# A change to a kernel

A Trainium2 kernel in raw Bass. Each change is traced through the code before it is run; then its result is given, and at the end why.

## The inputs

The reference program's inputs, by name, type and shape:

~~~text
L0_attn_x: float32 [2, 2048, 256]
L0_attn_Wq: float32 [256, 256]
L0_attn_bq: float32 [256]
L0_attn_Wk: float32 [256, 256]
L0_attn_bk: float32 [256]
L0_attn_Wv: float32 [256, 256]
L0_attn_bv: float32 [256]
L0_attn_Wo: float32 [256, 256]
L0_attn_bo: float32 [256]
L0_ffn_wqkv: float32 [2, 256, 1536]
L0_ffn_q_scale: float32 [2, 64]
L0_ffn_k_scale: float32 [2, 64]
L0_ffn_wo: float32 [2, 512, 256]
L0_ffn_ln_g: float32 [2, 256]
L0_ffn_ln_b: float32 [2, 256]
L0_ffn_w1: float32 [2, 256, 1364]
L0_ffn_b1: float32 [2, 1364]
L0_ffn_w2: float32 [2, 682, 256]
L0_ffn_b2: float32 [2, 256]
~~~

## The kernel

This version passes the check below. Parts that the changes do not touch are left out, as marked.

~~~python
from contextlib import ExitStack
import concourse.bass as bass
import numpy as np
from concourse import mybir
F32 = mybir.dt.float32
BF16 = mybir.dt.bfloat16
F32R = mybir.dt.float32r
ACT = mybir.ActivationFunctionType
ALU = mybir.AluOpType
AX = mybir.AxisListType
P = 128
B, T, C = 2, 2048, 256
NT = B * T // P
TB = T // P
# ... lines 15 to 18 left out
def identities(nc, block, ident, identb, made):
    @block.gpsimd
    def _(pool):
        nc.gpsimd.memset(ident[:], 0.0).then_inc(made, 1)
        pool.wait_ge(made, 1)
        nc.gpsimd.affine_select(out=ident[:], in_=ident[:], compare_op=ALU.not_equal, fill=1.0,
                                base=0, pattern=[[-1, P]], channel_multiplier=1).then_inc(made, 1)
        pool.wait_ge(made, 2)
        nc.gpsimd.tensor_copy(identb[:], ident[:]).then_inc(made, 1)
UNROLL = 4
class Step:
    def __init__(self, t, skipped, turn, tiles):
        self.t, self.skipped, self.turn = t, skipped, turn
        self.tiles = tiles
    def exists(self, d):
        return 0 <= self.t + self.skipped + d < self.tiles
    def layer(self, d):
        return (self.t + self.skipped + d) // NT
    def first(self, d):
        return self.turn is None and (self.t + self.skipped + d) % NT < 2
    def position(self, d):
        v = (self.t + self.skipped + d) % NT // 2
        return v if self.turn is None else v + UNROLL // 2 * self.turn
    def tile(self, d):
# ... lines 43 to 48 stand in the diff
    def on(self, sem, per_step, when=lambda step: True):
        self.sems[sem.name] = (sem, per_step, when)
        self.fallen[sem.name] = 0
        return sem
    def upto(self, sem, count):
        self.eng.wait_ge(sem, count - self.fallen[sem.name])
    def fall(self, steps):
        for sem, per_step, when in self.sems.values():
# ... lines 57 to 60 left out
def walk(waiter, segments, tiles):
    t, skipped = segments[0][0], 0
    for first, steps, turns in segments:
# ... lines 64 to 75 left out
GROUP = 4
QKV_LEAD = 4
def project_phase(nc, ins, x_sb, V1, qk_dram, ident, identb):
    with ExitStack() as ctx:
        sb = lambda n, s, d=F32: ctx.enter_context(nc.sbuf_tensor(n, s, d))
        ps = lambda n, s, d=F32: ctx.enter_context(nc.psum_tensor(n, s, d))
        sem = nc.alloc_semaphore
        HD = D1 // 2
# ... lines 84 to 88 left out
        cos_sb = sb("cos1_sb", [P, TB, HD])
        sin_sb = sb("sin1_sb", [P, TB, 2, HD])
# ... lines 91 to 94 left out
        minus_half = sb("minus_half0", [P, 1])
# ... lines 96 to 98 left out
        qk = sb("qk0", [P, 2, 2 * C])
        qk_cos = sb("qk_cos", [P, 2, 2 * C])
        qk_sin = sb("qk_sin", [P, 2, 2 * C])
        qk_rot = sb("qk_rot0", [P, 2, 2 * C])
# ... lines 103 to 112 left out
        stats_made, mv_made, var_made, rstd_made, nmr_made = (sem(f"{n}0_made") for n in ("stats", "mv", "var", "rstd", "nmr"))
        xn_made, xT_in_psum, xT_rounded, xT_split = sem("xn0_made"), sem("xT0_in_psum"), sem("xT0_rounded"), sem("xT0_split")
        proj_done, qk_copied, v_copied = sem("proj0_done"), sem("qk0_copied"), sem("v0_copied")
# ... lines 116 to 123 left out
        exists = lambda v: 0 <= v < NT
# ... lines 125 to 127 left out
        def _(sp):
# ... lines 129 to 131 left out
            for g in range(NT // GROUP):
                b, tokens = g * GROUP // TB, slice(g * GROUP % TB * P, (g * GROUP % TB + GROUP) * P)
                sp.wait_ge(qkT_split, GROUP * (g + 1))
                for part, tile in enumerate((hiT, loT)):
                    for c in range(4):
                        heads = slice(b * H1 + c % 2 * (H1 // 2), b * H1 + (c % 2 + 1) * (H1 // 2))
                        rows = qk_dram[c // 2, part, heads].rearrange("h d t -> (h d) t")
# ... lines 139 to 142 left out
        def _(dve):
            for t in steps:
# ... lines 145 to 178 left out
                if exists(t - 2):
                    v = t - 2
                    g, at = v // GROUP, v % GROUP
# ... lines 182 to 243 left out
        def _(act):
# ... lines 245 to 248 left out
            for t in steps:
                if exists(t + 1):
                    s = (t + 1) % 2
                    act.wait_ge(xT_in_psum, t + 2)
                    nc.scalar.copy(xT_hi[:, s], psT[:, s, 0:C]).then_inc(xT_rounded, 1)
                if exists(t + 2):
                    s = (t + 2) % 4
                    act.wait_ge(nmr_made, t + 3)
                    nc.scalar.activation(xn[:, s], x_sb[:, t + 2, :], ACT.Identity, bias=nmr[:, s:s + 1], scale=rstd[:, s:s + 1]).then_inc(xn_made, 1)
                if t == -2:
                    act.wait_ge(weights_loaded, 16)
                    nc.scalar.copy(w_hi[:], w_sb[:]).then_inc(w_rounded, 1)
                    act.wait_ge(bias_loaded, 16)
                    nc.scalar.copy(bias_hi[:], bias_sb[:]).then_inc(w_rounded, 1)
                if exists(t):
# ... lines 264 to 267 left out
                    nc.scalar.copy(qk[:, s], psQK[:, s]).then_inc(qk_copied, 1)
                    nc.scalar.copy(V1[:, b * H1:(b + 1) * H1, t % TB, :], psV[:, s, 0:C].rearrange("p (h d) -> p h d", h=H1)).then_inc(v_copied, 1)
                if exists(t - 2):
                    v = t - 2
                    g, at = v // GROUP, v % GROUP
# ... lines 273 to 275 left out
                    nc.scalar.copy(hiT[:, g % 2, :, at * P:(at + 1) * P], psR[:, v % 2].rearrange("p (c t) -> p c t", c=4)).then_inc(qkT_rounded, 1)
SPLIT_ROWS = 3 * D1
SCORE_ROWS = SPLIT_ROWS + 2
SECOND = P // 2
BLOCKS = T // 512
BANKS1 = 3
UNITS = 2
PROBS = 8
# ... lines 284 to 289 left out
def mask_and_shift(nc, pool, mask_sb, shift_sb):
    mask_made, shift_made = nc.alloc_semaphore("mask_made"), nc.alloc_semaphore("shift_made")
    nc.gpsimd.memset(shift_sb[:], 0.0).then_inc(shift_made, 1)
    pool.wait_ge(shift_made, 1)
    nc.gpsimd.affine_select(out=shift_sb[:, 0], in_=shift_sb[:, 0], compare_op=ALU.not_equal, fill=1.0,
                            base=1, pattern=[[-1, P]], channel_multiplier=1)
    nc.gpsimd.affine_select(out=shift_sb[:, 1], in_=shift_sb[:, 1], compare_op=ALU.not_equal, fill=1.0,
# ... lines 297 to 306 stand in the diff
        ps = lambda n, s, d=F32: ctx.enter_context(nc.psum_tensor(n, s, d))
        sem = nc.alloc_semaphore
        q_stack = sb("q_stack", [P, BODY, T], F32R)
        k_stack = sb("k_stack", [P, BODY, T], F32R)
        v_ones = sb("v_ones", [P, BODY, TB, VW])
        probs = sb("probs", [P, PROBS, 512])
# ... lines 313 to 322 left out
        for_max_loaded, for_scores_loaded, rows_loaded = ([sem(f"{name}_loaded{slot}") for slot in range(BODY)] for name in ("for_max", "for_scores", "rows"))
# ... lines 324 to 413 left out
        def _(pe):
# ... lines 415 to 423 left out
            def score_for_max(r, tile, block_of_keys, begun=None):
# ... lines 425 to 428 left out
                rows = slice(SECOND, SECOND + SPLIT_ROWS)
# ... lines 430 to 442 left out
            def score(r, s, j):
                item = BLOCKS * (TB * r + s) + j
# ... lines 445 to 468 left out
            def step(r, d, s, left, first=False):
# ... lines 470 to 499 left out
        def _(act):
# ... lines 501 to 510 left out
            def head(r, n, left):
                for d, s in steps():
# ... lines 513 to 515 left out
                    for j in range(BLOCKS):
                        if (d, s, j) == (0, ROWS_STEP, 3) and left >= 1:
                            place = [what[3] for what in aux_items(left)].index("rows")
# ... lines 519 to 527 left out
        def _(dve):
# ... lines 529 to 540 left out
            def write_output(r, n, unit):
                next_item()
                item = aux[:, unit, 0].rearrange("p (c j d) -> p c j d", c=4, j=4)
# ... lines 544 to 566 left out
def output_phase(nc, ins, x_sb, QO, ident, x1_dram, load_weights):
    with ExitStack() as ctx:
        sb = lambda n, s, d=F32: ctx.enter_context(nc.sbuf_tensor(n, s, d))
        ps = lambda n, s, d=F32: ctx.enter_context(nc.psum_tensor(n, s, d))
        sem = nc.alloc_semaphore
# ... lines 572 to 580 left out
        minus_half = sb("minus_half2", [P, 1])
# ... lines 582 to 588 left out
        stats_made, mv_made, var_made, rstd_made, nmr_made = ([sem(f"{x}2{j}_made") for j in range(2)] for x in ("stats", "mv", "var", "rstd", "nmr"))
# ... lines 590 to 635 left out
        def _(act):
# ... lines 637 to 640 left out
            for st in walk(w, OUT_SEGMENTS, NT):
# ... lines 642 to 644 left out
                if st.exists(2):
                    b = (st.t + 2) % 2
                    nc.scalar.copy(o_tile[:, st.slot(2)].rearrange("p (h d) -> p h d", d=D1),
                                   QO[:, b * H1:(b + 1) * H1, st.position(2), :]).then_inc(o_made, 1)
# ... lines 649 to 655 left out
        def _(dve):
# ... lines 657 to 659 left out
            def minus_mean_rstd(j, v, s):
                w.upto(rstd_made[j], v + 1)
                nc.vector.scalar_tensor_tensor(nmr[:, j, s:s + 1], mv[:, j, s, 0:1], -1.0, rstd[:, j, s:s + 1], ALU.mult, ALU.mult).then_inc(nmr_made[j], 1)
            def statistics(j, v, s, src):
                nc.vector.bn_stats(stats[:, j, s, :], src).then_inc(stats_made[j], 1)
# ... lines 665 to 667 left out
            for st in walk(w, OUT_SEGMENTS, NT):
# ... lines 669 to 672 left out
                if st.exists(-3):
                    w.upto(y_normed_made, t - 2)
                    x1_tile = x1_sb[:, (t - 3) % 2, st.position(-3), :]
                    nc.vector.tensor_tensor(x1_tile, y_normed[:, st.slot(-3)], x_sb[:, st.tile(-3), :], ALU.add).then_inc(x1_written, 1)
# ... lines 677 to 686 left out
LAYERS = 2
SPLIT_STEPS = (-2, -1)
H2, D2 = 8, 64
INNER = H2 * D2
HID = 682
HW = HID // P
HR = P // 2
# ... lines 694 to 701 stand in the diff
         + [(f"PT{j}", 0, "act" if j % 2 == 0 else "dve", 4 + j) for j in range(4)]
         + [("q", 2, "act", 0), ("k", 2, "act", 1), ("v", 2, "act", 2), ("hT", -1, "act", 3), ("oT", 0, "act", 0)]
         + [(f"H{j}", -1, "act", 1 + j) for j in range(3)]
         + [(f"S{j}", 1, "dve", 4 + j) for j in range(4)]
# ... lines 706 to 708 left out
BANK_OF = {name: b for name, _, _, b in ITEMS}
# ... lines 710 to 712 left out
SEGMENTS = ((-2, 5, 0), (3, UNROLL, 6), (27, 8, 0), (35, UNROLL, 6), (59, 8, 0))
# ... lines 714 to 716 left out
    before = sum((turns - 1) * steps for first, steps, turns in SEGMENTS if turns and first < NT)
    return step.t + before + d - (LAYERS - 1) * NT
def item_counts():
    ready, freed, n = {}, {}, {"ready": {"act": 0, "dve": 0}, "freed": {"act": 0, "dve": 0}}
    t, skipped = SEGMENTS[0][0], 0
    for first, steps, turns in SEGMENTS:
        for _ in range(steps):
            step = Step(t, skipped, None, LAYERS * NT)
# ... lines 725 to 736 left out
class Weights:
    def __init__(self, nc, ctx):
        sb = lambda n, s, d=F32: ctx.enter_context(nc.sbuf_tensor(n, s, d))
        sem = nc.alloc_semaphore
# ... lines 741 to 755 left out
    def x1_places(self, free_space):
        places, at = [], 0
# ... lines 758 to 778 left out
def feed_forward_phase(nc, weights, x_sb, free_space, x1_dram, x1_places, mask_sb, shift_sb, ident, identb):
    with ExitStack() as ctx:
        sb = lambda n, s, d=F32: ctx.enter_context(nc.sbuf_tensor(n, s, d))
        sem = nc.alloc_semaphore
        wqkv_sb, wo_sb, w1_sb, w2_sb = weights.wqkv, weights.wo, weights.w1, weights.w2
        qks_sb, cos_sb, sin_sb, b2_sb = weights.qk_scale, weights.cos, weights.sin, weights.b2
# ... lines 785 to 795 left out
        in_free = buffers_in(free_space)
        after_split = [buffers_in(wqkv_sb[:, l].rearrange("p k n -> p (k n)")) for l in range(LAYERS)]
        zero_col = sb("zero_col", [P, 1])
        minus_half = sb("minus_half3", [P, 2 * H2])
# ... lines 800 to 802 left out
        wqkv_hi = sb("wqkv3_hi", [P, LAYERS, NC, 3 * INNER], F32R)
        wqkv_lo = sb("wqkv3_lo", [P, LAYERS, NC, 3 * INNER], F32R)
        squares = in_free(2, INNER)
        qk = in_free(2, INNER)
# ... lines 807 to 817 stand in the diff
        sums = sb("sums3", [P, 4, 2])
        rsums = sb("rsums3", [P, 4, 2])
        PT = after_split[1](4, 2, 2, P)
        oT = after_split[0](4, P)
        x_mid = in_free(4, C)
# ... lines 823 to 835 left out
        ps = [ctx.enter_context(nc.psum_tensor(f"bank{b}", [P, 512], F32)) for b in range(BANKS)]
        bank = lambda name: ps[BANK_OF[name]]
        for_act, for_dve = sem("items_for_act"), sem("items_for_dve")
        by_act, by_dve = sem("read_by_act"), sem("read_by_dve")
        ready_sem, freed_sem = {"act": for_act, "dve": for_dve}, {"act": by_act, "dve": by_dve}
        loaded_pe, loaded_act, loaded_dve, loaded_pool = weights.loaded_pe, weights.loaded_act, weights.loaded_dve, weights.loaded_pool
# ... lines 842 to 848 stand in the diff
        wqkv_rounded, wqkv_split, xT_rounded = sem("wqkv_rounded"), sem("wqkv_split"), sem("xT_rounded")
        fstats_made, fmv_made, fvar_made, frstd_made, fnmr_made = (sem(f"{x}_made") for x in ("fstats", "fmv", "fvar", "frstd", "fnmr"))
        first_layer_done, last_x_written = sem("first_layer_done"), sem("last_x_written")
        ready, freed = item_counts()
        block = ctx.enter_context(nc.Block())
        @block.sync
        def _(sp):
            sp.wait_ge(first_layer_done, 1)
            for tiles, place, loaded in x1_places[:-1]:
                sp.dma_start(place, x1_dram[:, tiles]).then_inc(loaded, 16)
        @block.gpsimd
# ... lines 860 to 872 stand in the diff
                    w.upto(hmv_made, t)
                    nc.gpsimd.tensor_scalar(var_eps[:], mv[:, 1:2], EPS, None, ALU.add).then_inc(var_made, 1)
                    w.upto(var_made, t)
                    nc.gpsimd.tensor_tensor(out=rstd[:], in0=var_eps[:], in1=minus_half[:, 0:1], op=ALU.pow).then_inc(hrstd_made, 1)
                    nc.gpsimd.tensor_tensor(out=x_sb[:, st.tile(-1), :], in0=x_mid[:, st.slot(-1)], in1=b2_sb[:, st.layer(-1)], op=ALU.add).then_inc(x_b2_made, 1)
                if last_layer(-2)(st):
                    n = nth_last(st, -2)
                    w.upto(fmv_made, n + 1)
                    nc.gpsimd.tensor_scalar(fvar_eps[:], fmv[:, st.slot(-2), 1:2], EPS, None, ALU.add).then_inc(fvar_made, 1)
                    w.upto(fvar_made, n + 1)
                    nc.gpsimd.tensor_tensor(out=frstd[:, st.slot(-2)], in0=fvar_eps[:], in1=minus_half[:, 0:1], op=ALU.pow).then_inc(frstd_made, 1)
# ... lines 884 to 899 stand in the diff
            w.on(by_act, len(FREES["act"])), w.on(by_dve, len(FREES["dve"]))
            w.on(x_staged, 1), w.on(rotary_done, 1)
            last_in_bank = {}
            pe.wait_ge(loaded_pe[0], 16 * 4)
            def read(name, v):
                w.upto(freed_sem[FREED_BY[name]], freed[name, v])
            def begin(name, v):
                before = last_in_bank.get(BANK_OF[name])
                if before:
                    read(*before)
                last_in_bank[BANK_OF[name]] = (name, v)
                return bank(name)
            def end(instruction, name):
                instruction.then_inc(ready_sem[READY_FOR[name]], 1)
            for st in walk(w, SEGMENTS, LAYERS * NT):
# ... lines 915 to 930 left out
                if st.exists(-1):
                    read("Y", t - 1)
                    out = begin("shift", t - 1)
                    last = nc.tensor.matmul(out[:, 0:P], shift_sb[:, 0], x_mid[:, st.slot(-1), P:C], start=True, stop=st.first(-1))
                    if not st.first(-1):
                        last = nc.tensor.matmul(out[:, 0:P], shift_sb[:, 1], x_mid[:, st.slot(-3), P:C], start=False, stop=True)
                    end(last, "shift")
                if st.exists(0):
                    for j in range(4):
# ... lines 940 to 946 stand in the diff
                    if st.turn is None and t == SPLIT_STEPS[1] + 1:
                        pe.wait_ge(wqkv_split, 6)
                    read("xT", t + 2)
                    L = st.layer(2)
                    for a, name in enumerate(("q", "k", "v")):
# ... lines 952 to 959 left out
                if st.exists(-1):
                    read("shift", t - 1)
                    out = begin("hT", t - 1)
                    for k in range(NC):
                        last = nc.tensor.transpose(out[:, k * P:(k + 1) * P], hn[:, k * P:(k + 1) * P], ident[:])
                    end(last, "hT")
                if st.exists(0):
# ... lines 967 to 979 stand in the diff
                    for j in range(3):
                        out = begin(f"H{j}", t - 1)
                        for i, chunk in enumerate((2 * j, 2 * j + 1, HW + 2 * j, HW + 2 * j + 1) if j < 2 else (HW - 1, 2 * HW, 2 * HW - 1)):
                            for k in range(NC):
                                last = nc.tensor.matmul(out[:, i * P:(i + 1) * P], w1_sb[:, st.layer(-1), k, chunk * P:(chunk + 1) * P], hT[:, k],
                                                        start=(k == 0), stop=(k == NC - 1))
                        end(last, f"H{j}")
# ... lines 987 to 1001 stand in the diff
                    for c in range(4):
                        last = nc.tensor.matmul(out[:, 0:C], oT[:, c], wo_sb[:, st.layer(0), c], start=(c == 0), stop=(c == 3))
                    end(last, "Y")
                if st.exists(-1):
# ... lines 1006 to 1008 left out
                    for c in range(HC):
                        rows = slice(0, P if c < HW else HR)
# ... lines 1011 to 1013 left out
        def _(act):
# ... lines 1015 to 1019 left out
            def item(name, v):
                w.upto(for_act, ready[name, v])
                return bank(name)
            def round_wqkv(layer):
                act.wait_ge(loaded_pe[layer], 16 * 4)
                for a in range(3):
                    columns = slice(a * INNER, (a + 1) * INNER)
                    nc.scalar.copy(wqkv_hi[:, layer, :, columns], wqkv_sb[:, layer, :, columns]).then_inc(wqkv_rounded, 1)
            for st in walk(w, SEGMENTS, LAYERS * NT):
# ... lines 1029 to 1031 left out
                if st.exists(2):
                    src = item("xT", t + 2)
                    s = st.slot(2, 2)
                    nc.scalar.copy(xT_hi[:, s, P:P + 1], zero_col[:] if st.first(2) else carry_hi[:, st.slot(0)])
                    nc.scalar.copy(xT_hi[:, s, 0:P], src[:, 0:P])
                    nc.scalar.copy(carry_hi[:, st.slot(2)], src[:, C - 1:C])
                    nc.scalar.copy(xT_hi[:, s, P + 1:], src[:, P:C - 1]).then_inc(xT_rounded, 1)
                if st.exists(1):
# ... lines 1040 to 1054 stand in the diff
                    for k in range(NC):
                        last = nc.scalar.activation(hT[:, k], src[:, k * P:(k + 1) * P], ACT.Identity,
                                                    bias=lnb_sb[:, st.layer(-1), k:k + 1], scale=lng_sb[:, st.layer(-1), k:k + 1])
                    last.then_inc(by_act, 1)
                if st.exists(0):
                    src = item("oT", t)
                    nc.scalar.copy(oT[:].rearrange("p c t -> p (c t)"), src[:]).then_inc(by_act, 1)
                if st.exists(2):
                    src = item("v", t + 2)
                    nc.scalar.copy(v_sb[:, st.slot(2)], src[:]).then_inc(by_act, 1)
# ... lines 1065 to 1070 left out
                if st.exists(-1):
                    for j in range(3):
                        src = item(f"H{j}", t - 1)
                        for i in range(2):
                            chunk = 2 * j + i
                            if chunk < HW:
                                last = nc.scalar.activation(gate[:, chunk], src[:, (2 + i) * P:(3 + i) * P], ACT.Gelu,
                                                            bias=b1_sb[:, st.layer(-1), HW + chunk:HW + chunk + 1])
                            else:
                                last = nc.scalar.activation(gate[0:HR, chunk], src[HR:P, P:2 * P], ACT.Gelu, bias=b1_sb[HR:P, st.layer(-1), 2 * HW:])
                        last.then_inc(gate_made, 1)
# ... lines 1082 to 1091 stand in the diff
        def _(dve):
# ... lines 1093 to 1105 stand in the diff
                return bank(name)
            def split_wqkv(layer):
                for a in range(3):
                    dve.wait_ge(wqkv_rounded, 3 * layer + a + 1)
                    columns = slice(a * INNER, (a + 1) * INNER)
                    nc.vector.tensor_tensor(wqkv_lo[:, layer, :, columns], wqkv_sb[:, layer, :, columns],
                                            wqkv_hi[:, layer, :, columns], ALU.subtract).then_inc(wqkv_split, 1)
            def hidden(st, j):
                t = st.t
                w.upto(gate_made, 3 * (t - 1) + j + 1)
                for i in range(2):
                    chunk = 2 * j + i
                    rows, column = (slice(0, P), chunk) if chunk < HW else (slice(0, HR), 2 * HW)
                    last = nc.vector.scalar_tensor_tensor(act_T[rows, chunk], bank(f"H{j}")[rows, i * P:(i + 1) * P],
                                                          b1_dve[rows, st.layer(-1), column:column + 1], gate[rows, chunk], ALU.add, ALU.mult)
                last.then_inc(by_dve, 1)
            for st in walk(w, SEGMENTS, LAYERS * NT):
# ... lines 1123 to 1125 left out
                if st.exists(2):
                    w.upto(xT_rounded, t + 3)
                    src, s = item("xT", t + 2), st.slot(2, 2)
# ... lines 1129 to 1131 left out
                    nc.vector.tensor_tensor(xT_lo[:, s, P + 1:], src[:, P:C - 1], xT_hi[:, s, P + 1:], ALU.subtract).then_inc(by_dve, 1)
                if st.exists(-1):
# ... lines 1134 to 1137 left out
                    nc.vector.bn_stats(stats[:, 1], up[:, 0:P]).then_inc(hstats_made, 1)
                    w.upto(hstats_made, t)
                    nc.vector.bn_aggr(mv[:], stats[:]).then_inc(hmv_made, 1)
                if last_layer(-2)(st):
                    if not st.exists(-1):
                        dve.drain().then_inc(last_x_written, 1)
                        dve.wait_ge(last_x_written, 1)
                    nc.vector.bn_stats(fstats[:, st.slot(-2)], x_sb[:, st.tile(-2), :]).then_inc(fstats_made, 1)
                if last_layer(-3)(st):
                    w.upto(frstd_made, nth_last(st, -3) + 1)
                    nc.vector.scalar_tensor_tensor(fnmr[:, st.slot(-3)], fmv[:, st.slot(-3), 0:1], -1.0, frstd[:, st.slot(-3)], ALU.mult, ALU.mult).then_inc(fnmr_made, 1)
                if last_layer(-2)(st):
# ... lines 1150 to 1179 stand in the diff
                if t == SPLIT_STEPS[1] and st.turn is None:
# ... lines 1181 to 1200 stand in the diff
                if st.exists(-1):
                    src = item("F", t - 1)
                    w.upto(x_b2_made, t)
                    nc.vector.tensor_tensor(x_sb[:, st.tile(-1), :], src[:, 0:C], x_sb[:, st.tile(-1), :], ALU.add).then_inc(by_dve, 1)
def final_phase(nc, x_sb, x1_dram, x1_places, out):
    sem = nc.alloc_semaphore
    sum_made_dve, sum_made_pool, out_stored = sem("sum_made_dve"), sem("sum_made_pool"), sem("out_stored")
    out_tiles = out.rearrange("b (t p) c -> p (b t) c", p=P)
    STEP = 3
    pieces = []
    for n, (tiles, place, loaded) in enumerate(x1_places):
        for at in range(tiles.start, tiles.stop, STEP):
            end = min(at + STEP, tiles.stop)
            pieces.append((slice(at, end), place[:, at - tiles.start:end - tiles.start], loaded, n in (1, 2)))
    by_dve, by_pool = ([p for p in pieces if p[3] == late] for late in (False, True))
    with ExitStack() as ctx:
        block = ctx.enter_context(nc.Block())
        @block.sync
        def _(sp):
            tiles, place, loaded = x1_places[-1]
            sp.dma_start(place, x1_dram[:, tiles]).then_inc(loaded, 16)
# ... lines 1222 to 1229 left out
        def _(pool):
            for here, place, loaded, _ in by_pool:
                pool.wait_ge(loaded, 16)
                nc.gpsimd.tensor_tensor(out=x_sb[:, here], in0=x_sb[:, here], in1=place, op=ALU.add).then_inc(sum_made_pool, 1)
        @block.vector
        def _(dve):
            for here, place, loaded, _ in by_dve:
                dve.wait_ge(loaded, 16)
                nc.vector.tensor_tensor(x_sb[:, here], x_sb[:, here], place, ALU.add).then_inc(sum_made_dve, 1)
def program(nc, ins, out):
    with ExitStack() as ctx:
        hold = lambda c, n, s, d=F32: c.enter_context(nc.sbuf_tensor(n, s, d))
# ... lines 1242 to 1248 stand in the diff
        rows_dram = nc.dram_tensor("rows_dram", (NH, 2, T), F32).ap()
        with ExitStack() as till_fed:
            QO = hold(till_fed, "QO", [P, NH, TB, D1])
            with ExitStack() as heads:
                V1 = hold(heads, "V1", [P, NH, TB, D1])
# ... lines 1254 to 1261 left out
def kernel(**inputs):
# ... lines 1263 to 1270 left out
    half = np.arange(0, D2, 2, dtype=f32)
    inv2 = (f32(1.0) / f32(10000.0) ** (half / f32(D2))).astype(f32)
    fr2 = pos[:, None] * inv2[None, :]
    base = (half + f32(0.4 * D2)) / f32(1.4 * D2)
    power = (pos - f32(T // 2)) / f32(P // 2)
    scale = (base[None, :] ** power[:, None]).astype(f32)
# ... lines 1277 to 1314 left out
~~~

## The check

Each version is built for the chip and then run in the instruction-level simulator with its race detector on. The run must end, and the outputs must be finite and agree with the reference within bounds. A version can fail by a data race, a semaphore race, a deadlock, NaN or inf, wrong values, a read of memory that it has not written, or a refusal by the build. The simulator fills memory that was never written with NaN and refuses most reads of bytes that still belong to an earlier tile. The race detector takes semaphore waits and drains, with what follows from them, as order. Queue order serves between TensorE's matmuls and transposes, except in the row-tile case below; on another engine it does not order a compute instruction's write after an earlier compute instruction's read, whatever the distance. It also counts as data races, when nothing orders them, two engines on one PSUM bank and 32-partition quadrant, reads included; two matmuls from different row tiles of one tiling mode into one bank and quadrant; and two Pool instructions in which different Q7 cores both read or both write the same 16 partitions, the cores being counted from each operand's start partition. A wait on an engine's compute instruction covers its earlier compute instructions. Most reads of SBUF or PSUM bytes last written under another tensor's name are refused, padding included.

## Change 1, to the kernel above

~~~diff
--- before.py
+++ after.py
@@ -43,6 +43,16 @@
         return (self.t + self.skipped + d) % 2 * TB + self.position(d)
     def slot(self, d, n=4):
         return (self.t + d) % n
+    def current(self, d):
+        return self.slot(d) // 2
+    def key_blocks(self, d):
+        return (self.current(d),) if self.first(d) else (0, 1)
+    def tile_of_pair(self, d):
+        return (self.t + self.skipped + d) % 2
+    def table(self, d):
+        return (self.t + self.skipped + d) // 2 % 2
+    def pair(self, d):
+        return (self.t + d) // 2
 class Waiter:
     def __init__(self, eng):
         self.eng, self.sems, self.fallen = eng, {}, {}
@@ -297,10 +307,11 @@
                             base=-(P - 1), pattern=[[-1, P]], channel_multiplier=1)
     nc.gpsimd.memset(mask_sb[:], 0.0).then_inc(mask_made, 1)
     pool.wait_ge(mask_made, 1)
-    nc.gpsimd.affine_select(out=mask_sb[:, :, 0:P], in_=mask_sb[:, :, 0:P], compare_op=ALU.is_ge, fill=NO_KEY,
-                            base=0, pattern=[[0, 2], [1, P]], channel_multiplier=-1)
-    nc.gpsimd.affine_select(out=mask_sb[:, :, P:], in_=mask_sb[:, :, P:], compare_op=ALU.is_ge, fill=NO_KEY,
-                            base=0, pattern=[[0, 2], [-1, P]], channel_multiplier=1)
+    for keys in (slice(0, P), slice(2 * P, 3 * P)):
+        nc.gpsimd.affine_select(out=mask_sb[:, keys], in_=mask_sb[:, keys], compare_op=ALU.is_ge, fill=NO_KEY,
+                                base=0, pattern=[[1, P]], channel_multiplier=-1)
+    nc.gpsimd.affine_select(out=mask_sb[:, P:2 * P], in_=mask_sb[:, P:2 * P], compare_op=ALU.is_ge, fill=NO_KEY,
+                            base=0, pattern=[[-1, P]], channel_multiplier=1)
 def attention_phase(nc, qk_dram, rows_dram, QO, V1, mask_sb, shift_sb, ident):
     with ExitStack() as ctx:
         sb = lambda n, s, d=F32: ctx.enter_context(nc.sbuf_tensor(n, s, d))
@@ -694,8 +705,8 @@
 HC = HW + 1
 assert HID % P <= HR
 W1_CHUNKS = 2 * HW + 1
-NO_KEY = -1e30
-PAIRS = ((0, 2), (4, 6), (1, 3), (5, 7))
+NO_KEY, NO_SCORE = 1e30, 3e38
+PAIRS = ((0, 2), (1, 3), (4, 6), (5, 7))
 PLACE = {h: (j, u) for j, pair in enumerate(PAIRS) for u, h in enumerate(pair)}
 BANKS = 8
 ITEMS = ([("xT", 2, "act", 0), ("qT", 1, "act", 1), ("kT", 1, "act", 2), ("shift", -1, "dve", 3)]
@@ -807,11 +818,14 @@
         qk_cos = in_free(2, INNER)
         qk_sin = in_free(2, INNER)
         qk_rot = squares
+        qks_swapped = in_free(LAYERS, 2, D2)
+        cos_table = sb("cos_table", [P, 2, 2, D2])
+        sin_table = sb("sin_table", [P, 2, 2, D2])
         norm2 = sb("norm2", [P, 2 * H2])
         norm2_min = sb("norm2_min", [P, 2 * H2])
-        rnorm = sb("rnorm", [P, 2 * H2])
+        rnorm = sb("rnorm", [P, 2, 2 * H2])
         qT = after_split[0](4, P)
-        kT = sb("kT3", [P, 4, 4, P])
+        kT = sb("kT3", [P, 2, 2, 4, P])
         v_sb = in_free(4, INNER)
         probs = after_split[0](4, 2, 2 * P)
         negmax = sb("negmax3", [P, 4, 2])
@@ -842,7 +856,8 @@
         zero_made, half_made, qscale_made = (sem(f"{x}3_made") for x in ("zero", "half", "qscale"))
         x_staged, rotary_done = sem("x_staged"), sem("rotary_done")
         squares_made, norm2_made, sin_rnorm_made = sem("squares_made"), sem("norm2_made"), sem("sin_rnorm_made")
-        cos_made, rot_made = sem("cos3_made"), sem("rot3_made")
+        qk_copied, scales_made, cos_table_made, sin_table_made = (sem(n) for n in ("qk3_copied", "scales_made", "cos_table_made", "sin_table_made"))
+        rot_made = sem("rot3_made")
         max_made, exps_made, rsums_made = sem("max3_made"), sem("exps3_made"), sem("rsums3_made")
         hstats_made, hmv_made, hrstd_made = sem("hstats_made"), sem("hmv_made"), sem("hrstd_made")
         gate_made, x_b2_made, norm2_floor, var_made = sem("gate_made"), sem("x_b2_made"), sem("norm2_floor_made"), sem("var3_made")
@@ -860,13 +875,21 @@
         def _(pool):
             w = Waiter(pool)
             w.on(norm2_made, 1), w.on(hmv_made, 1)
-            w.on(norm2_floor, 1), w.on(var_made, 1)
+            w.on(norm2_floor, 1), w.on(var_made, 1), w.on(qk_copied, 2)
+            w.on(sin_table_made, 1, lambda step: step.exists(2) and step.tile_of_pair(2) == 0)
             w.on(fmv_made, 1, last_layer(-2)), w.on(fvar_made, 1, last_layer(-2))
             nc.gpsimd.memset(minus_half[:], -0.5).then_inc(half_made, 1)
             nc.gpsimd.memset(zero_col[:], 0.0).then_inc(zero_made, 1)
             pool.wait_ge(half_made, 1)
             nc.gpsimd.tensor_copy(x_stage[:, 0], x_sb[:, 0, :]).then_inc(x_staged, 1)
             pool.wait_ge(loaded_pool, 16 * 2)
+            def rotary_tables(place, layer, position):
+                by_half = lambda a: a.rearrange("p a (s d) -> p a s d", s=2)
+                for table, source, scales, made in ((cos_table, cos_sb, qks_sb, cos_table_made), (sin_table, sin_sb, qks_swapped, sin_table_made)):
+                    nc.gpsimd.tensor_tensor(out=by_half(table[:, place]), in0=source[:, position].unsqueeze(2).to_broadcast([P, 2, 2, D2 // 2]),
+                                            in1=by_half(scales[:, layer]), op=ALU.mult).then_inc(made, 1)
+            pool.wait_ge(scales_made, 2)
+            rotary_tables(0, 0, 0)
             for st in walk(w, SEGMENTS, LAYERS * NT):
                 t = st.t
                 if st.exists(-1):
@@ -884,16 +907,21 @@
                 if st.exists(3):
                     nc.gpsimd.tensor_copy(x_stage[:, st.slot(3, 2)], x_sb[:, st.tile(3), :]).then_inc(x_staged, 1)
                 if st.exists(2):
-                    w.upto(norm2_made, t + 3)
+                    if st.tile_of_pair(2) == 0:
+                        w.upto(sin_table_made, st.pair(2) + 1)
+                    w.upto(qk_copied, 2 * (t + 3))
                     q4 = qk[:].rearrange("p a (h d) -> p a h d", d=D2)
                     o4 = qk_sin[:].rearrange("p a (h d) -> p a h d", d=D2)
                     for lo, hi in ((0, D2 // 2), (D2 // 2, 0)):
                         nc.gpsimd.tensor_tensor(out=o4[:, :, :, lo:lo + D2 // 2], in0=q4[:, :, :, hi:hi + D2 // 2],
-                                                in1=sin_sb[:, st.position(2)].unsqueeze(2).to_broadcast([P, 2, H2, D2 // 2]),
+                                                in1=sin_table[:, st.table(2), :, lo:lo + D2 // 2].unsqueeze(2).to_broadcast([P, 2, H2, D2 // 2]),
                                                 op=ALU.mult).then_inc(sin_rnorm_made, 1)
+                    w.upto(norm2_made, t + 3)
                     nc.gpsimd.tensor_scalar(norm2_min[:], norm2[:], 1e-24, None, ALU.max).then_inc(norm2_floor, 1)
                     w.upto(norm2_floor, t + 3)
-                    nc.gpsimd.tensor_tensor(out=rnorm[:], in0=norm2_min[:], in1=minus_half[:], op=ALU.pow).then_inc(sin_rnorm_made, 1)
+                    nc.gpsimd.tensor_tensor(out=rnorm[:, st.slot(2, 2)], in0=norm2_min[:], in1=minus_half[:], op=ALU.pow).then_inc(sin_rnorm_made, 1)
+                if st.exists(3) and st.tile_of_pair(3) == 0:
+                    rotary_tables(st.table(3), st.layer(3), st.position(3))
         @block.tensor
         def _(pe):
             w = Waiter(pe)
@@ -940,7 +968,7 @@
                         read(f"S{j}", t)
                         out = begin(f"PT{j}", t)
                         for u in range(2):
-                            for kb in range(1 if st.first(0) else 0, 2):
+                            for kb in st.key_blocks(0):
                                 last = nc.tensor.transpose(out[:, (2 * u + kb) * P:(2 * u + kb + 1) * P], probs[:, j, u, kb * P:(kb + 1) * P], ident[:])
                         end(last, f"PT{j}")
                 if st.exists(2):
@@ -967,13 +995,14 @@
                     for j in range(4):
                         read(f"PT{j}", t)
                     out = begin("oT", t)
+                    blocks = st.key_blocks(0)
                     for c in range(4):
-                        for kb in range(1 if st.first(0) else 0, 2):
+                        for kb in blocks:
                             for half in range(2):
                                 j, u = PLACE[2 * c + half]
                                 last = nc.tensor.matmul(out[half * D2:(half + 1) * D2, c * P:(c + 1) * P],
-                                                        v_sb[:, st.slot(0 if kb else -2), (2 * c + half) * D2:(2 * c + half + 1) * D2], PT[:, j, u, kb],
-                                                        start=(kb == 0 or st.first(0)), stop=(kb == 1), tile_position=(0, half * D2))
+                                                        v_sb[:, st.slot(0) % 2 + 2 * kb, (2 * c + half) * D2:(2 * c + half + 1) * D2], PT[:, j, u, kb],
+                                                        start=(kb == blocks[0]), stop=(kb == blocks[-1]), tile_position=(0, half * D2))
                     end(last, "oT")
                 if st.exists(-1):
                     read("hT", t - 1)
@@ -987,15 +1016,19 @@
                 if st.exists(1):
                     read("qT", t + 1)
                     read("kT", t + 1)
-                    for j in range(4):
-                        out = begin(f"S{j}", t + 1)
-                        nc.tensor.matmul(out[:], identb[:], mask_sb[:].rearrange("p a k -> p (a k)"), start=True, stop=False, skip_group_check=True)
-                        for u, h in enumerate(PAIRS[j]):
-                            rows = slice(h % 2 * D2, (h % 2 + 1) * D2)
-                            for kb in range(1 if st.first(1) else 0, 2):
-                                last = nc.tensor.matmul(out[:, (2 * u + kb) * P:(2 * u + kb + 1) * P], qT[rows, h // 2, :],
-                                                        kT[rows, st.slot(1 if kb else -1), h // 2, :], start=False, stop=(u == 1 and kb == 1), skip_group_check=True)
-                        end(last, f"S{j}")
+                    blocks = st.key_blocks(1)
+                    n_keys = P * len(blocks)
+                    for both in ((0, 1), (2, 3)):
+                        outs = [begin(f"S{j}", t + 1) for j in both]
+                        for u in range(2):
+                            for j, out in zip(both, outs):
+                                h = PAIRS[j][u]
+                                rows = slice(h % 2 * D2, (h % 2 + 1) * D2)
+                                at = 2 * u * P + blocks[0] * P
+                                last = nc.tensor.matmul(out[:, at:at + n_keys].rearrange("p (b k) -> p b k", k=P), qT[rows, h // 2, :],
+                                                        kT[rows, st.slot(1) % 2, blocks[0]:blocks[-1] + 1, h // 2, :], start=True, stop=True)
+                                if u == 1:
+                                    end(last, f"S{j}")
                 if st.exists(0):
                     read("oT", t)
                     out = begin("Y", t)
@@ -1040,15 +1073,16 @@
                     src = item("qT", t + 1)
                     nc.scalar.copy(qT[:].rearrange("p c t -> p (c t)"), src[:]).then_inc(by_act, 1)
                     src = item("kT", t + 1)
-                    nc.scalar.copy(kT[:, st.slot(1)].rearrange("p c t -> p (c t)"), src[:]).then_inc(by_act, 1)
+                    nc.scalar.copy(kT[:, st.slot(1) % 2, st.current(1)].rearrange("p c t -> p (c t)"), src[:]).then_inc(by_act, 1)
                 if st.exists(0):
+                    blocks = slice(st.key_blocks(0)[0], st.key_blocks(0)[-1] + 1)
                     for j in (0, 2):
                         src = item(f"PT{j}", t).rearrange("p (u b q) -> p u b q", u=2, b=2)
-                        b0 = 1 if st.first(0) else 0
-                        nc.scalar.copy(PT[:, j, :, b0:], src[:, :, b0:]).then_inc(by_act, 1)
+                        nc.scalar.copy(PT[:, j, :, blocks], src[:, :, blocks]).then_inc(by_act, 1)
                 if st.exists(2):
                     for a, name in enumerate(("q", "k")):
                         src = item(name, t + 2)
+                        nc.scalar.copy(qk[:, a], src[:]).then_inc(qk_copied, 1)
                         nc.scalar.activation(squares[:, a], src[:], ACT.Square).then_inc(squares_made, 1)
                 if st.exists(-1):
                     src = item("hT", t - 1)
@@ -1082,10 +1116,9 @@
                 if st.exists(1):
                     for j in range(4):
                         w.upto(max_made, 4 * (t + 1) + j + 1)
-                        src = bank(f"S{j}")
-                        b0 = P if st.first(1) else 0
-                        for u, h in enumerate(PAIRS[j]):
-                            last = nc.scalar.activation(probs[:, j, u, b0:], src[:, u * 2 * P + b0:(u + 1) * 2 * P], ACT.Exp,
+                        keys = slice(st.key_blocks(1)[0] * P, (st.key_blocks(1)[-1] + 1) * P)
+                        for u in range(2):
+                            last = nc.scalar.activation(probs[:, j, u, keys], probs[:, j, u, keys], ACT.Exp, scale=-1.0,
                                                         bias=negmax[:, j, u:u + 1], accum_out=sums[:, j, u:u + 1])
                         last.then_inc(exps_made, 1)
         @block.vector
@@ -1093,13 +1126,16 @@
             w = Waiter(dve)
             w.on(for_dve, sum(r == "dve" for r in READY_FOR.values()))
             for s_, n in ((squares_made, 2), (sin_rnorm_made, 3), (gate_made, 3), (hrstd_made, 1), (x_b2_made, 1),
-                          (hstats_made, 1), (cos_made, 1), (rot_made, 1), (exps_made, 4), (rsums_made, 4), (xT_rounded, 1)):
+                          (hstats_made, 1), (rot_made, 1), (exps_made, 4), (rsums_made, 4), (xT_rounded, 1)):
                 w.on(s_, n)
             w.on(fstats_made, 1, last_layer(-2)), w.on(frstd_made, 1, last_layer(-3))
+            w.on(cos_table_made, 1, lambda step: step.exists(2) and step.tile_of_pair(2) == 0)
             dve.wait_ge(loaded_dve, 48)
             for l in range(LAYERS):
-                nc.vector.tensor_scalar(qks_sb[:, l, 0], qks_sb[:, l, 0], 8.0, None, ALU.mult).then_inc(qscale_made, 1)
+                nc.vector.tensor_scalar(qks_sb[:, l, 0], qks_sb[:, l, 0], -8.0, None, ALU.mult).then_inc(qscale_made, 1)
             dve.wait_ge(qscale_made, LAYERS)
+            nc.vector.tensor_scalar(qks_swapped[:, :, :, 0:D2 // 2], qks_sb[:, :, :, D2 // 2:], -1.0, None, ALU.mult).then_inc(scales_made, 1)
+            nc.vector.tensor_copy(qks_swapped[:, :, :, D2 // 2:], qks_sb[:, :, :, 0:D2 // 2]).then_inc(scales_made, 1)
             def item(name, v):
                 if READY_FOR[name] == "dve":
                     w.upto(for_dve, ready[name, v])
@@ -1150,30 +1186,25 @@
                     w.upto(fstats_made, nth_last(st, -2) + 1)
                     nc.vector.bn_aggr(fmv[:, st.slot(-2)], fstats[:, st.slot(-2)]).then_inc(fmv_made, 1)
                 if st.exists(0):
+                    blocks = slice(st.key_blocks(0)[0], st.key_blocks(0)[-1] + 1)
                     for j in (1, 3):
                         src = item(f"PT{j}", t).rearrange("p (u b q) -> p u b q", u=2, b=2)
-                        b0 = 1 if st.first(0) else 0
-                        nc.vector.tensor_copy(PT[:, j, :, b0:], src[:, :, b0:]).then_inc(by_dve, 1)
+                        nc.vector.tensor_copy(PT[:, j, :, blocks], src[:, :, blocks]).then_inc(by_dve, 1)
                 if st.exists(-1):
                     w.upto(hrstd_made, t)
                     nc.vector.tensor_scalar(hn[:, 0:P], mid[:, 0:P], mv[:, 0:1], rstd[:], ALU.subtract, ALU.mult)
                     nc.vector.tensor_scalar(hn[:, P:C], up[:, 0:P], mv[:, 0:1], rstd[:], ALU.subtract, ALU.mult).then_inc(by_dve, 1)
                 if st.exists(2):
+                    if st.tile_of_pair(2) == 0:
+                        w.upto(cos_table_made, st.pair(2) + 1)
                     for a, name in enumerate(("q", "k")):
                         w.upto(squares_made, 2 * (t + 2) + a + 1)
-                        nc.vector.tensor_tensor(qk[:, a].rearrange("p (h d) -> p h d", d=D2), bank(name)[:].rearrange("p (h d) -> p h d", d=D2),
-                                                qks_sb[:, st.layer(2), a].unsqueeze(1).to_broadcast([P, H2, D2]), ALU.mult).then_inc(by_dve, 1)
+                        nc.vector.tensor_tensor(qk_cos[:, a].rearrange("p (h d) -> p h d", d=D2), bank(name)[:].rearrange("p (h d) -> p h d", d=D2),
+                                                cos_table[:, st.table(2), a].unsqueeze(1).to_broadcast([P, H2, D2]), ALU.mult).then_inc(by_dve, 1)
                     nc.vector.tensor_reduce(norm2[:], squares[:].rearrange("p a (h d) -> p (a h) d", d=D2), AX.X, ALU.add).then_inc(norm2_made, 1)
-                if st.exists(2):
-                    w.upto(sin_rnorm_made, 3 * (t + 2) + 1)
-                    nc.vector.tensor_tensor(qk_cos[:].rearrange("p a (h d) -> p a h d", d=D2 // 2), qk[:].rearrange("p a (h d) -> p a h d", d=D2 // 2),
-                                            cos_sb[:, st.position(2)].unsqueeze(2).to_broadcast([P, 2, 2 * H2, D2 // 2]), ALU.mult).then_inc(cos_made, 1)
-                    w.upto(cos_made, t + 3)
                     w.upto(sin_rnorm_made, 3 * (t + 2) + 2)
-                    for half, op in ((0, ALU.subtract), (1, ALU.add)):
-                        of_half = lambda a: a.rearrange("p a (h s d) -> p a h s d", s=2, d=D2 // 2)[:, :, :, half]
-                        last = nc.vector.tensor_tensor(of_half(qk_cos), of_half(qk_cos), of_half(qk_sin), op)
-                    last.then_inc(rot_made, 1)
+                    nc.vector.tensor_tensor(qk_rot[:, 0], qk_cos[:, 0], qk_sin[:, 0], ALU.add)
+                    nc.vector.tensor_tensor(qk_cos[:, 1], qk_cos[:, 1], qk_sin[:, 1], ALU.add).then_inc(rot_made, 1)
                 if st.exists(-1):
                     for j in range(3):
                         hidden(st, j)
@@ -1181,20 +1212,28 @@
                     split_wqkv(1)
                 for j in range(4):
                     if st.exists(1):
-                        src = item(f"S{j}", t + 1).rearrange("p (u k) -> p u k", u=2)
-                        nc.vector.tensor_reduce(negmax[:, j], src[:, :, P if st.first(1) else 0:], AX.X, ALU.max, negate=True).then_inc(max_made, 1)
+                        src = item(f"S{j}", t + 1)
+                        blocks = st.key_blocks(1)
+                        n_keys, mask_at = P * len(blocks), P if len(blocks) == 1 or st.current(1) == 0 else 0
+                        for u, h in enumerate(PAIRS[j]):
+                            at = blocks[0] * P
+                            last = nc.vector.tensor_tensor_reduce(out=probs[:, j, u, at:at + n_keys], in0=src[:, 2 * u * P + at:2 * u * P + at + n_keys],
+                                                                  in1=mask_sb[:, mask_at:mask_at + n_keys], scale=rnorm[:, st.slot(1, 2), h:h + 1], scalar=NO_SCORE,
+                                                                  op0=ALU.add, op1=ALU.min, accum_out=negmax[:, j, u:u + 1])
+                        last.then_inc(max_made, 1)
                     if j == 1 and st.exists(2):
                         w.upto(rot_made, t + 3)
                         w.upto(sin_rnorm_made, 3 * (t + 2) + 3)
-                        nc.vector.tensor_tensor(qk_rot[:].rearrange("p a (h d) -> p (a h) d", d=D2), qk_cos[:].rearrange("p a (h d) -> p (a h) d", d=D2),
-                                                rnorm[:].unsqueeze(2).to_broadcast([P, 2 * H2, D2]), ALU.mult).then_inc(rotary_done, 1)
+                        nc.vector.tensor_tensor(qk_rot[:, 1].rearrange("p (h d) -> p h d", d=D2), qk_cos[:, 1].rearrange("p (h d) -> p h d", d=D2),
+                                                rnorm[:, st.slot(2, 2), H2:].unsqueeze(2).to_broadcast([P, H2, D2]), ALU.mult).then_inc(rotary_done, 1)
                 for j in range(4):
                     if st.exists(1):
                         w.upto(exps_made, 4 * (t + 1) + j + 1)
                         nc.vector.reciprocal(rsums[:, j], sums[:, j]).then_inc(rsums_made, 1)
                         w.upto(rsums_made, 4 * (t + 1) + j + 1)
-                        p4 = probs[:, j, :, P if st.first(1) else 0:]
-                        nc.vector.tensor_tensor(p4, p4, rsums[:, j].unsqueeze(2).to_broadcast([P, 2, P if st.first(1) else 2 * P]), ALU.mult).then_inc(by_dve, 1)
+                        blocks = st.key_blocks(1)
+                        p4 = probs[:, j, :, blocks[0] * P:(blocks[-1] + 1) * P]
+                        nc.vector.tensor_tensor(p4, p4, rsums[:, j].unsqueeze(2).to_broadcast([P, 2, P * len(blocks)]), ALU.mult).then_inc(by_dve, 1)
                     if j == 1 and st.exists(0):
                         src = item("Y", t)
                         nc.vector.tensor_tensor(x_mid[:, st.slot(0)], src[:, 0:C], x_sb[:, st.tile(0), :], ALU.add).then_inc(by_dve, 1)
@@ -1242,7 +1281,7 @@
         x_sb = hold(ctx, "x_sb", [P, NT, C])
         ident = hold(ctx, "ident", [P, P])
         identb = hold(ctx, "identb", [P, P], BF16)
-        mask_sb = hold(ctx, "mask_sb", [P, 2, 2 * P], BF16)
+        mask_sb = hold(ctx, "mask_sb", [P, 3 * P])
         shift_sb = hold(ctx, "shift_sb", [P, 2, P])
         x1_dram = nc.dram_tensor("x1_dram", (P, NT, C), F32).ap()
         qk_dram = nc.dram_tensor("qk_dram", (2, 2, NH, D1, T), F32).ap()
~~~

### Trace

1. The hunks, in order.
- Step gains `current`, `key_blocks`, `tile_of_pair`, `table`, `pair`.
- `mask_sb` becomes [P, 3P] F32 with +1e30 fills.
- `PAIRS` is reordered, and `NO_KEY, NO_SCORE` change.
- Buffers: `qks_swapped`, `cos_table` and `sin_table` are new, `rnorm` gets two slots, and `kT` becomes [2,2,4,P].
- Semaphores: `qk_copied`, `scales_made` and two table semaphores are added; `cos_made` is removed.
- Pool gains `rotary_tables`. Its sine products now wait on `qk_copied`, and `norm2_made` is waited on after them.
- PE: the PT, oT and S loops go by key block; the mask matmul is gone.
- ACT: it writes `qk` from q/k, and exponentiates `probs` in place.
- DVE: cosine products come straight from PSUM. The adds go into `qk_rot[:, 0]` and `qk_cos[:, 1]`. `tensor_tensor_reduce` replaces the max, and only the key half is normalised.
- `mask_sb` is redeclared.

2. Does the mask match the key order? Columns 0:P and 2P:3P keep k >= q (previous tile), and P:2P keeps q >= k (current tile). For t+1 = 0, slot 0 gives current 0, blocks (0,), mask_at P, which is the current mask. For t+1 = 2, current is 1, the order is (previous, current) and mask_at is 0. For t+1 = 4, current is 0, the order is (current, previous) and mask_at is P. Layer 1 starts at t = 32-20 = 12, slot 0. All agree.

3. Sign. Query scales are multiplied by -8, so S is the negated score. The output is reduced by min from 3e38, so `negmax` is the minimum, and Exp with `scale=-1.0` gives exp(min - x), at most 1; masked keys give 0. `qks_swapped` has its first half as minus the upper scales and its second half as the lower ones. That fits x1*cos - x2*sin and x2*cos + x1*sin. The values hold whether `tensor_tensor_reduce` applies `scale` before or after it adds the mask, since kept keys have mask 0 and masked keys stay huge either way; its builder is not printed. It has one PSUM input, which the Trainium skill's PSUM page allows for VectorE.

4. Row tiles in the S banks. Bank S0 gets heads 0 and 2, both at rows 0:64; S1 gets heads 1 and 3 at rows 64:128; S2 gets heads 4 and 6; S3 gets 5 and 7. Each bank sees one row tile only. The second `start=True` in a bank clears bits, but nothing accumulates there. For oT, the slot `st.slot(0) % 2 + 2 * kb` with t = 4 gives 0 (tile 4) and 2 (tile 2), the right values.

5. Can ACT overwrite `qk` while Pool still reads the last tile? ACT at step t first takes `item("qT", t + 1)`. PE registers `w.on(x_staged, 1), w.on(rotary_done, 1)`; its exact wait before the qT transposes is in left-out lines. Assuming it waits for rotary of t+1, DVE issued that after `w.upto(sin_rnorm_made, 3 * (t + 2) + 3)` of the step before, and Pool's reads are covered.

6. Is `rnorm` overwritten too early? Pool at step t writes slot t%2 after `norm2_made` t+3. DVE's last use of tile t's rnorm was in step t-1, earlier in its queue than that increment. A wait on an engine's compute instruction covers its earlier compute instructions, so this is ordered.

7. Tables. Pair 0 is made before the loop (count 1). Step -2 makes none (t+3 = 1); step -1 makes pair 1 into place 1 (count 2). DVE and Pool at t = 0 wait for pair(2)+1 = 2, satisfied. At t = 1, pair 2 overwrites place 0, last used for tile 1 in step -1; Pool's `norm2_made` wait of step 1 follows those DVE reads. Pool's own reads were waited for by DVE before that. Counts and order hold.

8. `probs` is now written by DVE. At step t it takes `item(f"S{j}", t + 1)`, and PE's S matmuls come after the PT{j} transposes that read the old probs. ACT waits `max_made`, and DVE waits `exps_made` before `p4`. Closed by those waits.

9. The removed `cos_made` wait. Which DVE accesses did that region order? Now DVE runs, at t = -2 (tile 0):
- cosine product to `qk_cos[:, 0]`, then to `qk_cos[:, 1]`;
- `tensor_reduce(norm2[:], squares[:]...)`, incrementing `norm2_made` to 1;
- `w.upto(sin_rnorm_made, 3 * (t + 2) + 2)`, that is 2;
- `tensor_tensor(qk_rot[:, 0], qk_cos[:, 0], qk_sin[:, 0], ALU.add)`.
The context line says `qk_rot = squares`. So the last instruction writes `squares[:, 0]`, the very bytes that the reduce reads. Does the wait for 2 order them? It would if Pool's sine products came after a wait on `norm2_made`.

10. Pool at t = -2: `w.upto(sin_table_made, 1)`, `w.upto(qk_copied, 2)`, sine half 0 (count 1), sine half 1 (count 2), and only then `w.upto(norm2_made, t + 3)`. Count 2 therefore says nothing about the reduce. In the old order `norm2_made` stood before both products, and the `qk_rot` write also came after `rot_made` and the third increment. Both links are gone for the query half.

11. Is there another path? `qk_copied` is incremented by ACT before the squares. Pool's other waits in a middle step t = 5 are `hmv_made`, `var_made` and perhaps `fmv_made`, all for DVE work ahead of the reduce in that step. `sin_table_made` is Pool's own. Nothing after the reduce feeds count 3*7+2 = 23. The last step with exists(2) is the same. The check says queue order outside TensorE does not order a write after an earlier read, whatever the distance. So a reduce of `squares` and the write of `qk_rot[:, 0]` are unordered on every tile.

12. A second exposure in the same place: `qk_cos` is written by DVE and then read by the adds with no wait on those writes, since `by_dve` is not waited on here by DVE. The Trainium skill's VectorE page says the DRAIN does not make a same-engine read-after-write safe, though it also reports one intervening DVE op removing the stale read. The reduce stands between, so this is weaker than step 11. The key half is written to `qk_rot[:, 1]` only after `rot_made` and the third increment, whose Pool instruction follows `norm2_made`; that half closes.

13. Forecast. The certain fault is the write-after-read on the `squares`/`qk_rot` alias, met at the first tile on every schedule; the values would probably come out right, but the detector should name it. Behind it stand the `qk_cos` read and the unprinted rules of `tensor_tensor_reduce`, which could make the build refuse first. A data race is expected.

Verdict before the run: it fails with a data race (chance of passing: 7 in 100).

### Result

The version failed with a data race.

~~~text
RaceCondition: Single-core race (core 0)
READ(QO) without proper synchronization with prior op WRITE(QO) which is DVE instruction #1582, but this READ is only synchronized with DVE instructions through #1581.
Prior Instruction I-11120 : DVE TensorTensor wait:S[squares_made]>=1 out=[dt.float32@QO_set+2560:[[8192, 128], [1, 512]]] in=[dt.float32@bank0_set:[[512, 128], [1, 512]], dt.float32@cos_table_set:[[256, 128], [0, 8], [1, 64]]] op=AluOpType.mult  update:S[read_by_dve]++1
Current Instruction I-11125 : DVE TensorTensor wait:S[sin_rnorm_made]>=2 out=[dt.float32@QO_set+512:[[8192, 128], [1, 512]]] in=[dt.float32@QO_set+2560:[[8192, 128], [1, 512]], dt.float32@QO_set+3584:[[8192, 128], [1, 512]]] op=AluOpType.add 
~~~

## Trying a fix

Step 12 names this fault: prior write #1582, `qk_cos[:, 0]` at QO+2560; current read, the query add with `sin_rnorm_made` >= 2. Step 11's unordered reduce shares the missing link. Count 3 follows `norm2_made`, covering reduce and cosine products while Pool's early sine order stays.

~~~diff
--- before.py
+++ after.py
@@ -1203,5 +1203,5 @@
                                                 cos_table[:, st.table(2), a].unsqueeze(1).to_broadcast([P, H2, D2]), ALU.mult).then_inc(by_dve, 1)
                     nc.vector.tensor_reduce(norm2[:], squares[:].rearrange("p a (h d) -> p (a h) d", d=D2), AX.X, ALU.add).then_inc(norm2_made, 1)
-                    w.upto(sin_rnorm_made, 3 * (t + 2) + 2)
+                    w.upto(sin_rnorm_made, 3 * (t + 2) + 3)
                     nc.vector.tensor_tensor(qk_rot[:, 0], qk_cos[:, 0], qk_sin[:, 0], ALU.add)
                     nc.vector.tensor_tensor(qk_cos[:, 1], qk_cos[:, 1], qk_sin[:, 1], ALU.add).then_inc(rot_made, 1)
~~~

The third increment comes from Pool's power, which follows `norm2_floor` and `norm2_made`, so both adds are ordered after the cosine products, the reduce and both sine products. No semaphore or buffer is added, and the DVE work that Pool needs is issued before the wait, so no deadlock arises. The left-out PE wait on `rotary_done` and the untested `tensor_tensor_reduce` remain the risk of a hidden second fault. Chance of passing: 85 in 100.

The patched version passed the check.

The run confirms that waiting for the third increment closes the reported read and lets the check pass; nothing ran on a chip. The patch cures the fault and keeps Pool's early sine products. It gives up the adds' overlap with Pool's clamp and power. Moving `w.upto(norm2_made, t + 3)` back before the sine products would, by the code, also close it, but would give up their early start.

## Why change 1 failed

The check's statement decides the case: waits and drains give order, and DVE queue order does not. Before the change, `w.upto(cos_made, t + 3)` protected the reads of `qk_cos`, and Pool's early `norm2_made` wait put the reduce before the `squares` overwrite.

Chip harm is not settled. The Trainium skill's VectorE page denies that DRAIN makes such a read safe, yet reports one intervening DVE op removing the stale read; here the key product and the reduce intervene.

The trace in hindsight. The outcome was reached by a different lead cause: steps 9 to 11 rest on the `squares`/`qk_rot` overwrite, while the message names the `qk_cos` read that step 12 found. Step 12 is false in "so this is weaker": the check credits no intervening op, and this pair is the one reported. Step 13 is false in "the detector should name it", since the message names the other pair. The missing order of step 11 follows from the code, but no message names that pair; the patched version does not have it, since the third increment follows the reduce. Step 13's doubt that the build might refuse `tensor_tensor_reduce` is settled. Step 11 is false in counting `var_made` among the waits "all for DVE work": Pool's own `tensor_scalar` raises it, so it gives no order after the reduce either, and the step's conclusion stands. Step 5 rested on left-out lines.

To carry over. When a same-engine semaphore wait is removed, or a producer on another engine is moved ahead of a wait, list every buffer that the wait covered and trace the remaining waits back to that engine: here the Pool count that DVE waited for had stopped depending on the DVE instructions just before it.
